# Edge place lookup: accumulating all groups' places in one PSUM bank, and turning them into per-edge columns at the start of phase A

A Trainium2 kernel in raw Bass, reviewed for correctness before it was run.

## The reference

~~~python
import numpy as np
import jax
import jax.numpy as jnp
def _softmax(x, axis=-1):
    return jax.nn.softmax(x, axis=axis)
def _gelu(x):
    return jax.nn.gelu(x, approximate=True)
def _silu(x):
    return jax.nn.silu(x)
def _sigmoid(x):
    return jax.nn.sigmoid(x)
def _layernorm(x, axis=-1, eps=1e-05):
    m = jnp.mean(x, axis=axis, keepdims=True)
    v = jnp.var(x, axis=axis, keepdims=True)
    return (x - m) / jnp.sqrt(v + eps)
def _scatter_add(tgt, idx, src, axis=0):
    return tgt.at[idx].add(src)
def _segment_sum(src, seg, n):
    return jax.ops.segment_sum(src, seg, n)
kernel_name = 'mk_gnn_resnorm_d2_gnn_r64_44184e'
def setup_inputs(seed: int=0):
    np.random.seed(seed)
    _w = jnp.asarray
    def _rec_inputs():
        import jax
        import jax.numpy as jnp
        _gk = jax.random.key(seed)
        x = -0.000202 + 1 * jax.random.normal(jax.random.fold_in(_gk, 1), (100000, 128), jnp.float32)
        src = jax.random.randint(jax.random.fold_in(_gk, 2), (25000,), 0, 100000, jnp.int32)
        dst = jnp.minimum((100000 * jax.random.uniform(jax.random.fold_in(_gk, 3), (25000,)) ** 2.0).astype(jnp.int32), 99999)
        _o = jnp.argsort(dst, stable=True)
        src = src[_o]
        dst = dst[_o]
        return (x, src, dst)
    x, src, dst = _rec_inputs()
    def _L0_gnn_setup():
        import jax, jax.numpy as jnp
        import numpy as np
        N_NODES = 50000
        N_EDGES = 9375
        D_IN = 128
        D_OUT = 128
        key = jax.random.key(seed)
        k1, k2, k3, k4 = jax.random.split(key, 4)
        x = jax.random.normal(k1, (N_NODES, D_IN), dtype=jnp.float32)
        edge_index = jax.random.randint(k2, (2, N_EDGES), 0, N_NODES, dtype=jnp.int64)
        W1 = jax.random.normal(k3, (2 * D_IN, D_OUT), dtype=jnp.float32) * (1.0 / np.sqrt(2 * D_IN))
        b1 = jnp.zeros((D_OUT,), dtype=jnp.float32)
        W2 = jax.random.normal(k4, (D_OUT, D_OUT), dtype=jnp.float32) * (1.0 / np.sqrt(D_OUT))
        b2 = jnp.zeros((D_OUT,), dtype=jnp.float32)
        return {'x': x, 'edge_index': edge_index, 'W1': W1, 'b1': b1, 'W2': W2, 'b2': b2}
    _L0_gnn_all = _L0_gnn_setup()
    _L0_gnn_in = {k: v for k, v in _L0_gnn_all.items() if k in ('W1', 'b1', 'W2', 'b2')}
    del _L0_gnn_all
    def _L1_gnn_setup():
        import jax, jax.numpy as jnp
        import numpy as np
        N_NODES = 50000
        N_EDGES = 12500
        D_IN = 128
        D_OUT = 128
        key = jax.random.key(seed)
        ks = jax.random.split(key, 8)
        x = jax.random.normal(ks[0], (N_NODES, D_IN), dtype=jnp.float32)
        edge_index = jax.random.randint(ks[1], (2, N_EDGES), 0, N_NODES, dtype=jnp.int64)
        s = 1.0 / np.sqrt(D_IN)
        so = 1.0 / np.sqrt(D_OUT)
        W1 = jax.random.uniform(ks[2], (D_IN, D_OUT), jnp.float32, -s, s)
        b1 = jax.random.uniform(ks[3], (D_OUT,), jnp.float32, -s, s)
        W2 = jax.random.uniform(ks[4], (D_OUT, D_OUT), jnp.float32, -so, so)
        b2 = jax.random.uniform(ks[5], (D_OUT,), jnp.float32, -so, so)
        Wres = jax.random.uniform(ks[6], (D_IN, D_OUT), jnp.float32, -s, s)
        bres = jax.random.uniform(ks[7], (D_OUT,), jnp.float32, -s, s)
        return {'x': x, 'edge_index': edge_index, 'W1': W1, 'b1': b1, 'W2': W2, 'b2': b2, 'Wres': Wres, 'bres': bres}
    _L1_gnn_all = _L1_gnn_setup()
    _L1_gnn_in = {k: v for k, v in _L1_gnn_all.items() if k in ('W1', 'b1', 'W2', 'b2', 'Wres', 'bres')}
    del _L1_gnn_all
    return {'x': x, 'src': src, 'dst': dst, 'L0_gnn_W1': _L0_gnn_in['W1'], 'L0_gnn_b1': _L0_gnn_in['b1'], 'L0_gnn_W2': _L0_gnn_in['W2'], 'L0_gnn_b2': _L0_gnn_in['b2'], 'L1_gnn_W1': _L1_gnn_in['W1'], 'L1_gnn_b1': _L1_gnn_in['b1'], 'L1_gnn_W2': _L1_gnn_in['W2'], 'L1_gnn_b2': _L1_gnn_in['b2'], 'L1_gnn_Wres': _L1_gnn_in['Wres'], 'L1_gnn_bres': _L1_gnn_in['bres']}
def reference(x, src, dst, L0_gnn_W1, L0_gnn_b1, L0_gnn_W2, L0_gnn_b2, L1_gnn_W1, L1_gnn_b1, L1_gnn_W2, L1_gnn_b2, L1_gnn_Wres, L1_gnn_bres):
    import jax
    import jax.numpy as jnp
    def _L0_gnn_ref(x, edge_index, W1, b1, W2, b2):
        import jax, jax.numpy as jnp
        import numpy as np
        N_NODES = 50000
        N_EDGES = 9375
        D_IN = 128
        D_OUT = 128
        row, col = (edge_index[0], edge_index[1])
        x_col = x[col]
        feat = jnp.concatenate([x_col, x[row] - x_col], axis=-1)
        h = jax.nn.relu(feat @ W1 + b1)
        messages = h @ W2 + b2
        out = jax.ops.segment_max(messages, col, num_segments=x.shape[0])
        out = jnp.where(jnp.isneginf(out), jnp.zeros_like(out), out)
        return out
    def _L1_gnn_ref(x, edge_index, W1, b1, W2, b2, Wres, bres):
        import jax, jax.numpy as jnp
        import numpy as np
        N_NODES = 50000
        N_EDGES = 12500
        D_IN = 128
        D_OUT = 128
        src = edge_index[0]
        dst = edge_index[1]
        agg = jax.ops.segment_sum(x[src], dst, num_segments=x.shape[0])
        h = x + agg
        h = jnp.maximum(h @ W1 + b1, 0.0) @ W2 + b2
        res = x @ Wres + bres
        return res + h
    edge_index = jnp.stack([src, dst])
    x = _layernorm(x + _L0_gnn_ref(x, edge_index, L0_gnn_W1, L0_gnn_b1, L0_gnn_W2, L0_gnn_b2), axis=-1)
    x = _layernorm(x + _L1_gnn_ref(x, edge_index, L1_gnn_W1, L1_gnn_b1, L1_gnn_W2, L1_gnn_b2, L1_gnn_Wres, L1_gnn_bres), axis=-1)
    return x
_drawn_inputs = setup_inputs
def setup_inputs(seed=0):
    import zlib
    import numpy as np
    out = dict(_drawn_inputs(seed))
    spreads = {'L0_gnn_b1': (0.0, 0.32), 'L0_gnn_b2': (0.0, 0.1)}
    factors = {'L1_gnn_b1': 3.307}
    for name, (base, spread) in spreads.items():
        noise = np.random.default_rng([zlib.crc32(name.encode()), seed]).standard_normal(out[name].shape)
        drawn = base * np.exp(spread * noise) if base else spread * noise
        out[name] = jnp.asarray(drawn.astype(out[name].dtype))
    for name, factor in factors.items():
        out[name] = (out[name] * factor).astype(out[name].dtype)
    return out
~~~

## The kernel before

This version passed the check below.

Parts that the change does not touch are left out, as marked.

~~~python
from contextlib import ExitStack
import concourse.bass as bass
from concourse import mybir
FP32 = mybir.dt.float32
BF16 = mybir.dt.bfloat16
FP16 = mybir.dt.float16
I32 = mybir.dt.int32
ALU = mybir.AluOpType
ACT = mybir.ActivationFunctionType
AX = mybir.AxisListType
P = 128
EPS = 1e-5
TILES = 4
ROWS = TILES * P
SLOTS = 4
BIG = 1 << 21
LOWEST = -3.0e38
PART = 512
def gnn_program(nc, x, src, dst, e_w1, e_b1, e_w2, e_b2, w1, b1, w2, b2, wres, bres, out):
    N, D = x.shape
    E = src.shape[0]
    UNITS = -(-N // ROWS)
    BODIES = UNITS // SLOTS
    assert UNITS == BODIES * SLOTS and N % 32 == 0
    GROUPS = -(-E // ROWS)
    OF_PARITY = [len(range(q, GROUPS, 2)) for q in range(2)]
    ETILES = GROUPS * TILES
    FULL = E // P
    REST = E - FULL * P
    STEPS = GROUPS + 3
    HEAD = 8
    FIRST_A = HEAD + STEPS
    A_STEPS = 4
    A_UNITS = GROUPS // A_STEPS
    BORDER = FIRST_A + A_UNITS
    FIRST_B = BORDER + SLOTS
    FIRST_C = FIRST_B + STEPS
    SRC_FIRST = GROUPS
    LAST = BODIES - 1
    XD_SLOTS = 2 * SLOTS
    FLIGHT = 16
    EARLY = GROUPS // 2 + 1
    assert FIRST_C + SLOTS < UNITS and D == P and N <= PART * PART
    ctx = ExitStack()
    with ctx:
        def sb(name, shape, dt=FP32):
            return ctx.enter_context(nc.sbuf_tensor(name, shape, dt))
        def ps(name):
            return ctx.enter_context(nc.psum_tensor(name, [P, ROWS], FP32))
        def sem(name):
            return ctx.enter_context(nc.semaphore(name))
        def sems(name, n):
            return [sem(f"{name}{i}") for i in range(n)]
        x1e_table = nc.dram_tensor("x1e_table", [2 * GROUPS * ROWS, D], FP32, kind="Internal").ap()
        x1eT_spill = nc.dram_tensor("x1eT_spill", [P, GROUPS * ROWS], FP32, kind="Internal").ap()
        src_dram = nc.dram_tensor("src_dram", [ETILES, P], FP32, kind="Internal").ap()
        mask_dram = nc.dram_tensor("mask_dram", [2, ETILES, P], BF16, kind="Internal").ap()
        ident = sb("ident", [P, P])
        center = sb("center", [P, P])
        raw = sb("raw", [P, 6, P])
        W1A, W1B, EW2, W1R, W2R, RES = range(6)
        wd = sb("wd", [P, P])
        wc1 = sb("wc1", [P, P])
# ... lines 64 to 78 left out
        WHOLE = E // ROWS
        assert WHOLE % SLOTS == 0
        last_dst = sb("last_dst", [1, WHOLE], I32)
        stores_16 = sb("stores_16", [1, WHOLE], I32)
# ... lines 83 to 91 left out
        junk = sb("junk", [P, 2, ROWS])
        edge_rows = sb("edge_rows", [P, ETILES * P])
        xd_early = sb("xd_early", [P, SLOTS, ROWS])
        xsT = sb("xsT", [P, 2, ROWS])
        xdT = sb("xdT", [P, 2, ROWS])
        ehT = sb("ehT", [P, 2, ROWS])
        x1eT = sb("x1eT", [P, 2, ROWS])
        scanT, zT, x1e_rows = shared[:, 0:2, :], shared[:, 2:4, :], shared[:, 4:6, :]
        mask = sb("mask", [P, 2, ROWS], BF16)
        bn_x = sb("bn_x", [P, TILES, 6])
        mv_e = sb("mv_e", [P, 2, 2 * TILES, 2])
        sd_e = sb("sd_e", [P, 2, 2 * TILES])
        rs_e = sb("rs_e", [P, 2, 2 * TILES])
        zsT_sum = scanT
        sumT = xsT
        eh2T = ehT
        src_bc = sb("src_bc", [P, SLOTS, ROWS])
        steps = shared[:, 2:6, :].bitcast(FP16).rearrange("p n (h d) -> p n h d", h=2)
        match = sb("match", [P, 2, ROWS], FP16)
        deltas = sb("deltas", [P, 2, 2, P], FP16)
        first = sb("first", [P, 2])
        place_w = sb("place_w", [P, 4], FP16)
        row_number = sb("row_number", [P, 1], I32)
        src_value, valid = ehT[:, 0, 0:2 * P], ehT[:, 0, 2 * P:4 * P]
        int_parts = ehT[:, 1, :].bitcast(I32).rearrange("p (a n) -> p a n", a=2)
        parts = x1eT[:, 0, :].rearrange("p (a n) -> p a n", a=2)
        parts_above = x1eT[:, 1, :].rearrange("p (a n) -> p a n", a=2)
        places = shared[:, 0, 0:2 * ETILES].rearrange("p (n c) -> p n c", c=2)
        own_row, to_match = shared[:, 1, 0:ETILES], shared[:, 1, ETILES:2 * ETILES]
        psT = ps("psT")
        psH = ps("psH")
        psY = [ps("psY0"), ps("psY1")]
        psE = [ps(f"psE{i}") for i in range(4)]
        s_w = sem("weights_loaded")
        s_i = sem("indices_loaded")
        s_is = sem("src_indices_loaded")
        s_iz = sem("index_pads_written")
        s_last = sem("last_dst_loaded")
        s_c = sem("constants_built")
        s_turn = sem("scatter_turn")
        s_c2 = sem("center_built")
        s_dv = sem("setup_vector_steps")
        s_pe = sem("setup_tensor_steps")
        s_mst = sem("masks_stored")
        s_srcst = sem("src_values_stored")
        s_above = sem("parts_above_loaded")
        s_deltas = sem("deltas_built")
        s_place = sem("places_ready")
        s_rown = sem("row_numbers_written")
        s_own = sem("own_rows_written")
        src_loaded = sems("src_loaded", SLOTS)
        steps_done = sem("steps_done")
        cand_done = sem("cand_done")
        match_done = sem("match_done")
        pos_done = sem("pos_done")
        places_done = sem("places_done")
        x_loaded = sems("x_loaded", SLOTS)
        stored = sems("stored", SLOTS)
        bn1_done = sem("bn1_done")
        var1_done = sem("var1_done")
        x1_done = sem("x1_done")
        t_done = sem("t_done")
        xT_done = sem("xT_done")
        w1_done = sem("w1_done")
        hT_done = sem("hT_done")
        y_done = sem("y_done")
        var2_done = sem("var2_done")
        std_done = sem("std_done")
        rstd_done = sem("rstd_done")
        o_done = sem("o_done")
        landed = sems("indirect_landed", FLIGHT)
        mask_loaded = sems("mask_loaded", 2)
        tx_done = sem("tx_done")
        xsT_done = sem("xsT_done")
        xdT_done = sem("xdT_done")
        eh_done = sem("eh_done")
        ehT_done = sem("ehT_done")
# ... lines 169 to 195 left out
        SRC_IDX_STEP = 2
        WEIGHT_STEPS = SRC_IDX_STEP + 7
        SRC_STEP = WEIGHT_STEPS + 2
        SCAT_STEP = WEIGHT_STEPS + 4
        MASK_STEP = WEIGHT_STEPS + 6
        IDX_STEP = WEIGHT_STEPS + 7
        PARTS_STEP = IDX_STEP + 4
        SETUP_STEPS = PARTS_STEP + 1
        BODY_SHIFT = (SLOTS * ROWS).bit_length() - 1
        assert SLOTS * ROWS == 1 << BODY_SHIFT
        HALF = P * P
        A_ROWS, B_ROWS, Y_ROWS = slice(0, TILES), slice(TILES, 2 * TILES), slice(2 * TILES, 3 * TILES)
# ... lines 208 to 221 left out
        def wait(eng, s, n):
            if n > 0:
                eng.wait_ge(s, n)
        def tiles(ap):
            return ap.rearrange("p (t d) -> p t d", t=TILES)
        def cut(t):
            return slice(t * P, (t + 1) * P)
        def xd_rows(g):
            return (src_bc if g // SLOTS % 2 else xd_early)[:, g % SLOTS, :]
        def group_rows(g):
            return edge_rows[:, g * ROWS:(g + 1) * ROWS]
        def joint(s):
            return slice(0 if s >= 2 else TILES, 2 * TILES if s <= GROUPS else TILES)
        def is_joint(s):
            return 1 <= s <= GROUPS + 1
        def roots_of(n, y=False):
            first = 0 if is_unit(n + 2) else TILES
            last = 3 * TILES if y else 2 * TILES if is_unit(n - 3) else TILES
            return slice(first, last)
        def walk(head, dense, lead_s, step_s, lead_a, step_a, lead_b, step_b, lead_b_early=False):
            for n in range(HEAD):
                head(n)
# ... lines 244 to 261 left out
        def _(sp):
# ... lines 263 to 280 left out
            def store_sources():
                sp.wait_ge(s_dv, SRC_STEP)
                for h in range(2):
                    rows = P if h == 0 else ETILES - P
                    sp.dma_start(src_dram[h * P:h * P + rows, :], src_value[0:rows, cut(h)]).then_inc(s_srcst, 16)
            def store_masks():
                sp.wait_ge(s_dv, MASK_STEP)
# ... lines 288 to 320 left out
            def store_x1e(g):
                if is_group(g):
                    wait(sp, x1e_done, g + 1)
                    sp.dma_start(x1e_table[g * ROWS:(g + 1) * ROWS, :].rearrange("(t p) d -> p t d", p=P),
                                 tiles(x1e_rows[:, g % 2, :])).then_inc(tabled[g % 2], 16)
            def store_own(g):
                if is_group(g):
                    at = (GROUPS + g) * ROWS
                    wait(sp, scaled_done, g + 1)
                    sp.dma_start(x1e_table[at:at + ROWS, :].rearrange("(t p) d -> p t d", p=P),
                                 tiles(group_rows(g))).then_inc(own_tabled[g % 2], 16)
            def spill(g):
                if is_group(g):
                    wait(sp, x1eT_done, g + 1)
                    sp.dma_start(x1eT_spill[:, g * ROWS:(g + 1) * ROWS], x1eT[:, g % 2, :]).then_inc(spilled[g % 2], 16)
            def lead_a():
                sp.wait_ge(match_done, GROUPS)
# ... lines 338 to 346 left out
            def feed_b(g):
                if is_group(g):
# ... lines 349 to 351 left out
                    wait(sp, ye_done, g - 1)
                    sp.dma_start(x1eT[:, g % 2, :], x1eT_spill[:, g * ROWS:(g + 1) * ROWS]).then_inc(x1eT_loaded[g % 2], 16)
            def lead_b():
                for q in range(2):
# ... lines 356 to 387 left out
            sp.dma_start(last_dst[0:1, :], dst[0:WHOLE * ROWS].rearrange("(o g e) -> o g e", o=1, e=ROWS)[:, :, ROWS - 1],
                         allow_slow_non_contiguous=True).then_inc(s_last, 16)
            walk(head, dense, lead_s, step_s, lead_a, step_a, lead_b, step_b, lead_b_early=True)
            for k in range(SLOTS):
                sp.wait_ge(stored[k], 16 * BODIES)
        @block.gpsimd
        def _(pool):
# ... lines 395 to 403 left out
            nc.gpsimd.affine_select(out=center[:, :], in_=center[:, :], compare_op=ALU.not_equal, fill=1.0 - 1.0 / P,
                                    base=0, pattern=[[-1, P]], channel_multiplier=1).then_inc(s_c, 1)
            nc.gpsimd.iota(row_number[:, :], pattern=[[0, 1]], base=0, channel_multiplier=1).then_inc(s_rown, 1)
            nc.gpsimd.iota(idx[:, 3, 0:ETILES], pattern=[[P, ETILES]], base=GROUPS * ROWS,
                           channel_multiplier=1).then_inc(s_own, 1)
            pool.wait_ge(s_dv, SRC_IDX_STEP)
            SRC, DST, SCAT, PLACE = range(4)
            limit = pool.alloc_register("last_row")
            pool.reg_mov(limit, N - 1)
            def gather(to, table, what, t, n):
                if n >= FLIGHT:
                    await_landing(pool, n - FLIGHT)
                nc.gpsimd.indirect_dma_start(to, None, table, bass.IndirectOffsetOnAxis(idx[:, what, t:t + 1], 0)).then_inc(landed[n % FLIGHT], 16)
            def scatter(table, frm, t, n):
                await_landing(pool, n - FLIGHT)
                nc.gpsimd.indirect_dma_start(table, bass.IndirectOffsetOnAxis(idx[:, SCAT, t:t + 1], 0), frm, None,
                                             bounds_check=limit, oob_is_err=False).then_inc(landed[n % FLIGHT], 16)
            def gather_src(g):
                for t in range(TILES):
# ... lines 423 to 440 left out
            for g in range(GROUPS):
                for t in range(TILES):
                    gather(edge_rows[:, cut(g * TILES + t)], x1e_table, PLACE, g * TILES + t, z_number(g) + t)
            def stores_needed(g):
                top = g + SLOTS - 1
# ... lines 446 to 449 left out
            for g in range(GROUPS):
                r = g % SLOTS
                pool.wait_ge(res_done, g + 1)
                if g < WHOLE and r == 0:
                    for k in range(SLOTS):
                        pool.wait_ge(stored[k], count)
# ... lines 456 to 459 left out
                for t in range(TILES):
                    if t == TILES - 1 and r == SLOTS - 1 and g + 1 < WHOLE:
                        count = stores_needed(g + 1)
                    scatter(out, edge_rows[:, cut(g * TILES + t)], g * TILES + t, scatter_number(g) + t)
            for n in range(scatter_number(GROUPS) - FLIGHT, scatter_number(GROUPS)):
                await_landing(pool, n)
        @block.vector
        def _(dve):
# ... lines 468 to 473 left out
            def stats(bn, rows, done):
                for t in range(TILES):
                    last = v.bn_stats(bn[:, t, :], rows[:, cut(t)])
                last.then_inc(done, 1)
            def center_scale(to, rows, mv, rs, done):
                for t in range(TILES):
                    last = v.tensor_scalar(to[:, cut(t)], rows[:, cut(t)], mv[:, t, 0:1], rs[:, t:t + 1],
                                           ALU.subtract, ALU.mult)
                last.then_inc(done, 1)
# ... lines 483 to 486 left out
            def norm1_var(n):
                if is_unit(n):
# ... lines 489 to 491 left out
                    last.then_inc(var1_done, 1)
            def recip(n, y=False):
                part = roots_of(n, y)
                dve.wait_ge(std_done, n + 3)
# ... lines 496 to 503 left out
            def finish(n):
                if is_unit(n):
# ... lines 506 to 509 left out
                    wait(dve, stored[n % SLOTS], 16 * (n // SLOTS))
                    v.tensor_tensor(tiles(o_rows[:, n % SLOTS, :]), tiles(psY[n % 2][:, :]),
                                    rs[:, slot, B_ROWS].unsqueeze(2).broadcast_to([P, TILES, P]),
                                    ALU.mult).then_inc(o_done, 1)
            def dense(n):
                norm1_scale(n + 1)
                norm1_var(n + 2)
                norm1_stats(n + 3)
                recip(n)
                if n >= FIRST_B:
                    finish(n - 3)
            def compare(g):
                if is_group(g):
                    r = g % SLOTS
                    dve.wait_ge(src_loaded[r], 16 * (g // SLOTS + 1))
                    wait(dve, pos_done, g - SLOTS + 1)
                    v.tensor_scalar(steps[:, r, 0, :], src_bc[:, r, :], first[:, 0:1], None, ALU.is_ge)
                    v.tensor_scalar(steps[:, r, 1, :], src_bc[:, r, :], first[:, 1:2], None,
                                    ALU.is_ge).then_inc(steps_done, 1)
            def find(g):
                if is_group(g):
                    q = g % 2
                    dve.wait_ge(cand_done, g + 1)
                    wait(dve, pos_done, g - 1)
                    v.tensor_tensor(match[:, q, :], psE[q][:, :], src_bc[:, g % SLOTS, :],
                                    ALU.is_equal).then_inc(match_done, 1)
            def keep_places(g):
                if is_group(g):
                    dve.wait_ge(pos_done, g + 1)
                    v.tensor_copy(places[:, g * TILES:(g + 1) * TILES, :],
                                  psE[2 + g % 2][:, 0:2 * TILES]
                                  .rearrange("p (n c) -> p n c", c=2)).then_inc(places_done, 1)
            def lead_s():
                dve.wait_ge(s_above, 32)
                v.tensor_tensor(deltas[:, :, :, :].rearrange("p a h j -> p a (h j)"), parts, parts_above,
                                ALU.subtract).then_inc(s_deltas, 1)
            def step_s(s, n):
                compare(s)
                norm1_scale(n + 1)
                find(s - 2)
                norm1_var(n + 2)
                norm1_stats(n + 3)
                recip(n)
                keep_places(s - 3)
            def lead_a():
                dve.wait_ge(places_done, GROUPS)
                dve.wait_ge(s_own, 1)
                v.tensor_copy(own_row, idx[:, 3, 0:ETILES]).then_inc(s_place, 1)
                dve.wait_ge(s_place, 1)
                v.scalar_tensor_tensor(out=to_match, in0=places[:, :, 0], scalar=-float(P), in1=own_row, op0=ALU.add,
                                       op1=ALU.subtract).then_inc(s_place, 1)
                dve.wait_ge(s_place, 2)
                v.tensor_tensor(to_match, to_match, places[:, :, 1], ALU.mult).then_inc(s_place, 1)
                dve.wait_ge(s_place, 3)
                v.tensor_tensor(idx[:, 3, 0:ETILES], to_match, own_row, ALU.add).then_inc(s_place, 1)
                copy_xs(0)
            def copy_xs(g):
                if is_group(g):
                    dve.wait_ge(ts_done, g + 1)
                    wait(dve, eh_done, g - 1)
                    v.tensor_copy(xsT[:, g % 2, :], psE[0][:, :]).then_inc(xsT_done, 1)
            def xs_stats(g):
                if is_group(g):
                    for t in range(TILES):
                        await_landing(dve, src_number(g) + t)
                    stats(bn_x, group_rows(g), bnx_done)
            def xs_var(g):
                if is_group(g):
                    dve.wait_ge(bnx_done, g + 1)
                    for t in range(TILES):
                        last = v.bn_aggr(mv_e[:, (g + 1) % 2, TILES + t, :], bn_x[:, t, :])
                    last.then_inc(varx_done, 1)
            def both_recip(s):
                if is_joint(s):
                    part = joint(s)
                    dve.wait_ge(stde_done, s)
                    v.reciprocal(rs_e[:, s % 2, part], sd_e[:, s % 2, part]).then_inc(rstde_done, 1)
            def scale_z(s):
                g = s - 2
                if is_group(g):
# ... lines 590 to 592 left out
                    wait(dve, tabled[q], 16 * (g // 2))
                    v.tensor_tensor(tiles(x1e_rows[:, q, :]), tiles(psE[3][:, :]),
                                    rs_e[:, s % 2, 0:TILES].unsqueeze(2).broadcast_to([P, TILES, P]),
                                    ALU.mult).then_inc(x1e_done, 1)
# ... lines 597 to 613 left out
            def step_a(s, n, h):
# ... lines 615 to 619 left out
                xs_var(s)
                copy_xs(s + 1)
                if n is not None:
                    if h == 0:
# ... lines 624 to 636 left out
                    v.tensor_tensor_scan(zsT_sum[:, q, :], mask[:, q, :], psE[0][:, :],
                                         0.0 if g == 0 else zsT_sum[:, 1 - q, ROWS - 1:ROWS],
                                         ALU.mult, ALU.add).then_inc(sum_done, 1)
            def add_dst(g):
                if is_group(g):
                    q = g % 2
                    dve.wait_ge(x1eT_loaded[q], 16 * (g // 2 + 1))
                    dve.wait_ge(sum_done, g + 1)
                    wait(dve, we_done, g - 1)
                    v.tensor_tensor(sumT[:, q, :], zsT_sum[:, q, :], x1eT[:, q, :], ALU.add).then_inc(hsum_done, 1)
            def lead_b():
                dve.wait_ge(eh_done, GROUPS)
            def step_b(s, n):
                norm1_scale(n + 1)
                norm1_var(n + 2)
                norm1_stats(n + 3)
                segment_sum(s)
                add_dst(s)
                recip(n, is_group(s - 2))
                finish(n - 3)
            v.memset(eps_col[:, :], EPS)
            v.memset(place_w[:, 1:2], 1.0)
            v.memset(place_w[:, 2:3], float(P))
            v.memset(place_w[:, 3:4], 0.0)
            v.memset(parts_above[0:1, :, 0:P], 0.0)
            dve.wait_ge(s_rown, 1)
            v.tensor_copy(place_w[:, 0:1], row_number[:, :])
            dve.wait_ge(s_is, 16 * 3)
            link(v.tensor_copy(idx_f[:, 0, :, :], idx_in[:, 0, :, :]))
            norm1_stats(0)
            norm1_var(0)
            dve.wait_ge(s_pe, 1)
            link(v.tensor_copy(idx[:, 0, :], psE[0][:, 0:2 * P]))
            assert step[0] == SRC_IDX_STEP
            norm1_stats(1)
            recip(-2)
            norm1_var(1)
            norm1_scale(0)
            recip(-1)
            dve.wait_ge(s_w, 16 * 11)
            dve.wait_ge(s_c, 1)
            v.tensor_tensor(wd[:, :], raw[:, W1A, :], raw[:, W1B, :], ALU.subtract)
            link(v.tensor_tensor(wtmp[:, 0, :], raw[:, RES, :], ident[:, :], ALU.add))
            dve.wait_ge(s_pe, 2)
            v.tensor_copy(wc1[:, :], psE[2][:, 0:P])
            link(v.tensor_copy(wtmp[:, 1:3, :], psE[2][:, P:3 * P].rearrange("p (a b) -> p a b", a=2)))
            link(v.tensor_tensor(brow[:, 2, :], brow[:, 0, :], brow[:, 1, :], ALU.add))
            link(v.reduce_sum(bsum[:, 0:1], brow[:, 2, :], axis=AX.X))
# ... lines 685 to 688 left out
            link(v.scalar_tensor_tensor(out=wcr[:, :], in0=brow[:, 2, :], scalar=1.0 / P, in1=psE[3][:, 0:P],
                                        op0=ALU.mult, op1=ALU.add))
            assert step[0] == WEIGHT_STEPS
            norm1_stats(2)
            def set_sources():
# ... lines 694 to 696 left out
                link(v.tensor_scalar(src_value, idx_f[:, 0, :, :].rearrange("p h e -> p (h e)"), 1.0 / PART, 1.0,
                                     ALU.mult, ALU.add))
                assert step[0] == SRC_STEP
            def set_scatters():
                link(v.tensor_tensor(same[:, :, :], idx_f[:, 1, :, :], idx_f[:, 3, :, :], ALU.is_equal))
                link(v.scalar_tensor_tensor(out=idx_f[:, 2, :, :], in0=same[:, :, :], scalar=float(BIG),
                                            in1=idx_f[:, 2, :, :], op0=ALU.mult, op1=ALU.add))
                assert step[0] == SCAT_STEP
            def set_masks():
                link(v.tensor_tensor(same[:, :, :], idx_f[:, 1, :, :], idx_f[:, 4, :, :], ALU.is_equal))
                v.tensor_scalar(mask_rows[:, 0, :, :], same[:, :, :], 1.0, -LOWEST, ALU.subtract, ALU.mult)
                link(v.tensor_copy(mask_rows[:, 1, :, :], same[:, :, :]))
                assert step[0] == MASK_STEP
            def set_indices():
                dve.wait_ge(s_pe, 4)
                v.tensor_copy(idx[:, 1, :], psE[1][:, 0:2 * P])
                link(v.tensor_copy(idx[:, 2, :], psE[1][:, 2 * P:4 * P]))
                assert step[0] == IDX_STEP
            def set_parts():
                dst_in = idx_in[:, 2, :, :].rearrange("p h e -> p (h e)")
                v.tensor_scalar(int_parts[:, 0, :], dst_in, PART.bit_length() - 1, None, ALU.arith_shift_right)
                link(v.tensor_scalar(int_parts[:, 1, :], dst_in, PART - 1, None, ALU.bitwise_and))
                link(v.tensor_copy(parts, int_parts))
                link(v.tensor_scalar(valid, idx_f[:, 2, :, :].rearrange("p h e -> p (h e)"), float(BIG), None, ALU.is_lt))
                v.scalar_tensor_tensor(out=parts[:, 0, :], in0=parts[:, 0, :], scalar=1.0, in1=valid,
                                       op0=ALU.add, op1=ALU.mult)
                link(v.scalar_tensor_tensor(out=parts[:, 1, :], in0=parts[:, 1, :], scalar=1.0 / PART, in1=valid,
                                            op0=ALU.mult, op1=ALU.mult))
                assert step[0] == PARTS_STEP
            def set_stores():
                dve.wait_ge(s_last, 16)
                link(v.tensor_scalar(stores_16[:, :], last_dst[:, :], BODY_SHIFT, 4, ALU.arith_shift_right,
                                     ALU.logical_shift_left))
                assert step[0] == SETUP_STEPS
            def head(n):
                dense(n)
# ... lines 733 to 744 left out
        def _(act):
# ... lines 746 to 767 left out
            def norm2_var(n):
                if is_unit(n):
                    act.wait_ge(y_done, n + 1)
                    squares(junk[:, 0, :], psY[n % 2], mv[:, (n + 3) % SLOTS, B_ROWS, :], var2_done)
            def root(n, y=False):
                part = roots_of(n, y)
                if is_unit(n + 2):
# ... lines 775 to 839 left out
            def copy_x1eT(g):
                if is_group(g):
                    q = g % 2
                    act.wait_ge(xt_done, g + 1)
                    wait(act, spilled[q], 16 * (g // 2))
                    a.activation(x1eT[:, q, :], psE[1][:, :], ACT.Copy, bias=1.0).then_inc(x1eT_done, 1)
            def lead_a():
                copy_xd(0)
# ... lines 848 to 876 left out
            def finish1(g, n):
                if is_group(g):
                    act.wait_ge(rstd_done, n + 3)
                    for t in range(TILES):
                        at = 2 * TILES + t
                        last = a.activation(edge_rows[:, cut(g * TILES + t)], psE[2 + g % 2][:, cut(t)],
                                            ACT.Copy, scale=rs[:, n % SLOTS, at:at + 1])
                    last.then_inc(res_done, 1)
# ... lines 885 to 898 left out
        def _(pe):
            t_ = nc.tensor
            def transpose4(to, rows, done=None, number=None):
                for t in range(TILES):
                    if number is not None:
                        await_landing(pe, number + t)
                    last = t_.transpose(to[:, cut(t)], rows[:, cut(t)], ident[:, :])
                if done is not None:
                    last.then_inc(done, 1)
            def product_rows(to, h, xt, done):
                for t in range(TILES):
                    t_.matmul(to[:, cut(t)], h[:, cut(t)], wc2[:, :], start=t == 0, stop=False, skip_group_check=True)
                    last = t_.matmul(to[:, cut(t)], xt[:, cut(t)], wcr[:, :], start=False, stop=t == TILES - 1,
                                     skip_group_check=True)
                last.then_inc(done, 1)
            def first_product(n):
                if is_unit(n):
                    pe.wait_ge(xT_done, n + 1)
                    wait(pe, hT_done, n)
                    t_.matmul(psH[:, :], wc1[:, :], xT[:, n % SLOTS, :], start=True, stop=True).then_inc(w1_done, 1)
            def transposed(n):
                if is_unit(n):
# ... lines 921 to 934 left out
            def transpose_indices():
                pe.wait_ge(s_dv, SCAT_STEP)
                for n in range(2):
                    for h in range(2):
                        last = t_.transpose(psE[1][:, cut(2 * n + h)], idx_f[:, 1 + n, h, :], ident[:, :])
                last.then_inc(s_pe, 1)
            def head(n):
                if n > 0:
                    dense(n)
                if n == 2:
                    transpose_indices()
            def lead_s():
                pe.wait_ge(s_dv, IDX_STEP)
                pe.wait_ge(s_deltas, 1)
            def candidates(g):
                if is_group(g):
                    q = g % 2
                    pe.wait_ge(steps_done, g + 1)
                    wait(pe, match_done, g - 1)
                    for a in range(2):
                        for h in range(2):
                            last = t_.matmul(psE[q][:, :], deltas[:, a, h, :], steps[:, g % SLOTS, h, :],
                                             start=a + h == 0, stop=a + h == 2)
                    last.then_inc(cand_done, 1)
            def place(g):
                if is_group(g):
                    q, r = g % 2, g % SLOTS
                    pe.wait_ge(match_done, g + 1)
                    wait(pe, places_done, g - 1)
                    for t in range(TILES):
                        to = psE[2 + q][:, 2 * t:2 * t + 2]
                        t_.matmul(to, match[:, q, cut(t)], place_w[:, 0:2], start=True, stop=False,
                                  skip_group_check=True)
                        t_.matmul(to, steps[:, r, 0, cut(t)], place_w[:, 2:4], start=False, stop=False,
                                  skip_group_check=True)
                        last = t_.matmul(to, steps[:, r, 1, cut(t)], place_w[:, 2:4], start=False, stop=True,
                                         skip_group_check=True)
                    last.then_inc(pos_done, 1)
            def step_s(s, n):
                candidates(s - 1)
                first_half(n)
                second_product(n - 2)
                place(s - 2)
            def transpose_in(g):
                if is_group(g):
                    wait(pe, ehT_done, g)
                    transpose4(psE[0], group_rows(g), ts_done, src_number(g))
                    wait(pe, xdT_done, g)
                    wait(pe, x1eT_done, g - 2)
                    transpose4(psE[1], xd_rows(g), tx_done, dst_number(g))
            def lead_a():
                pe.wait_ge(match_done, GROUPS)
                pe.wait_ge(places_done, GROUPS)
                transpose_in(0)
            def edge_product1(g):
                if is_group(g):
                    q = g % 2
                    pe.wait_ge(xsT_done, g + 1)
                    pe.wait_ge(xdT_done, g + 1)
                    t_.matmul(psE[0][:, :], wd[:, :], xdT[:, q, :], start=True, stop=False)
                    t_.matmul(psE[0][:, :], raw[:, W1B, :], xsT[:, q, :], start=False, stop=True).then_inc(eh_done, 1)
            def edge_product2(g):
                if is_group(g):
                    pe.wait_ge(ehT_done, g + 1)
                    wait(pe, max_done, g)
                    t_.matmul(psE[2][:, :], raw[:, EW2, :], ehT[:, g % 2, :], start=True, stop=True).then_inc(m_done, 1)
            def center_z(g):
                if is_group(g):
                    q = g % 2
                    pe.wait_ge(zT_done, g + 1)
                    wait(pe, x1e_done, g)
                    for t in range(TILES):
                        last = t_.matmul(psE[3][:, cut(t)], zT[:, q, cut(t)], center[:, :], start=t == 0,
                                         stop=t == TILES - 1, skip_group_check=True)
                    last.then_inc(bt_done, 1)
            def transpose_x1e(g):
                if is_group(g):
                    pe.wait_ge(x1e_done, g + 1)
                    pe.wait_ge(xdT_done, min(g + 3, GROUPS))
                    wait(pe, x1eT_done, g)
                    transpose4(psE[1], x1e_rows[:, g % 2, :], xt_done)
            def step_a(s, n, h):
                edge_product2(s - 1)
                edge_product1(s)
                transpose_x1e(s - 2)
                center_z(s - 1)
                transpose_in(s + 1)
                if n is not None:
                    if h == 0:
                        first_product(n - 1)
                    if h == 1:
                        transposed(n)
# ... lines 1027 to 1032 left out
            def edge_product3(g):
                if is_group(g):
                    q = g % 2
                    pe.wait_ge(hsum_done, g + 1)
                    wait(pe, eh2_done, g)
                    t_.matmul(psE[1][:, :], wc1[:, :], sumT[:, q, :], start=True, stop=True).then_inc(we_done, 1)
            def edge_product4(g):
                if is_group(g):
                    q = g % 2
                    pe.wait_ge(eh2_done, g + 1)
                    wait(pe, res_done, g - 1)
                    product_rows(psE[2 + q], eh2T[:, q, :], x1eT[:, q, :], ye_done)
            def lead_b():
                pe.wait_ge(x1eT_done, GROUPS)
# ... lines 1047 to 1055 left out
            for h in range(2):
                last = t_.transpose(psE[0][:, cut(h)], idx_f[:, 0, h, :], ident[:, :])
            last.then_inc(s_pe, 1)
            transposed(0)
            pe.wait_ge(s_w, 16 * 11)
            pe.wait_ge(s_dv, SRC_IDX_STEP + 1)
            t_.matmul(psE[2][:, 0:P], center[:, :], raw[:, W1R, :], start=True, stop=True)
            t_.matmul(psE[2][:, P:2 * P], wtmp[:, 0, :], center[:, :], start=True, stop=True)
            t_.transpose(psE[2][:, 2 * P:3 * P], raw[:, W2R, :], ident[:, :]).then_inc(s_pe, 1)
            pe.wait_ge(s_dv, SRC_IDX_STEP + 2)
            t_.matmul(psE[3][:, 0:P], wtmp[:, 1, :], center[:, :], start=True, stop=True)
            t_.matmul(psE[3][:, P:2 * P], wtmp[:, 2, :], center[:, :], start=True, stop=True).then_inc(s_pe, 1)
            pe.wait_ge(s_dv, WEIGHT_STEPS)
            walk(head, dense, lead_s, step_s, lead_a, step_a, lead_b, step_b)
_INS = ["x", "src", "dst", "L0_gnn_W1", "L0_gnn_b1", "L0_gnn_W2", "L0_gnn_b2", "L1_gnn_W1", "L1_gnn_b1",
        "L1_gnn_W2", "L1_gnn_b2", "L1_gnn_Wres", "L1_gnn_bres"]
def kernel(**inputs):
    import numpy as np
    import concourse.bacc as bacc
    from concourse.bass_utils import run_bass_kernel_spmd
    nc = bacc.Bacc("TRN2", target_bir_lowering=False, num_devices=1)
    arrays, args = {}, []
    for name in _INS:
        a = np.ascontiguousarray(inputs[name])
        arrays[f"in_{name}"] = a
        args.append(nc.dram_tensor(f"in_{name}", a.shape, mybir.dt.from_np(a.dtype), kind="ExternalInput").ap())
    shape = inputs["x"].shape
    args.append(nc.dram_tensor("out_0", shape, FP32, kind="ExternalOutput").ap())
# ... lines 1084 to 1087 left out
~~~

## The change

The place step used twelve small two-column matmuls per group, and the vector engine evacuated each group's result. The new version uses three 512-column matmuls per group. A sliding window over a mostly zero `place_w` steers group g's place and match count to rows 2g and 2g+1 of `psE[2]`, so all 49 groups accumulate in one bank. `lead_a` copies the bank out once, transposes it through `psE[3]`, and scatters it into `places` in the old order. This removes the per-group PSUM handshake and many small instructions.

~~~diff
--- before.py
+++ after.py
@@ -38,8 +38,11 @@
     SRC_FIRST = GROUPS
     LAST = BODIES - 1
     XD_SLOTS = 2 * SLOTS
     FLIGHT = 16
+    PAIR_AT = 2 * GROUPS - 2
+    WINDOW = PAIR_AT + P
+    assert 2 * GROUPS <= P
     EARLY = GROUPS // 2 + 1
     assert FIRST_C + SLOTS < UNITS and D == P and N <= PART * PART
     ctx = ExitStack()
     with ctx:
@@ -109,16 +112,17 @@
         steps = shared[:, 2:6, :].bitcast(FP16).rearrange("p n (h d) -> p n h d", h=2)
         match = sb("match", [P, 2, ROWS], FP16)
         deltas = sb("deltas", [P, 2, 2, P], FP16)
         first = sb("first", [P, 2])
-        place_w = sb("place_w", [P, 4], FP16)
+        place_w = sb("place_w", [P, 2, WINDOW], FP16)
         row_number = sb("row_number", [P, 1], I32)
         src_value, valid = ehT[:, 0, 0:2 * P], ehT[:, 0, 2 * P:4 * P]
         int_parts = ehT[:, 1, :].bitcast(I32).rearrange("p (a n) -> p a n", a=2)
         parts = x1eT[:, 0, :].rearrange("p (a n) -> p a n", a=2)
         parts_above = x1eT[:, 1, :].rearrange("p (a n) -> p a n", a=2)
         places = shared[:, 0, 0:2 * ETILES].rearrange("p (n c) -> p n c", c=2)
         own_row, to_match = shared[:, 1, 0:ETILES], shared[:, 1, ETILES:2 * ETILES]
+        place_rows = x1eT[:, 1, :]
         psT = ps("psT")
         psH = ps("psH")
         psY = [ps("psY0"), ps("psY1")]
         psE = [ps(f"psE{i}") for i in range(4)]
@@ -143,8 +147,10 @@
         steps_done = sem("steps_done")
         cand_done = sem("cand_done")
         match_done = sem("match_done")
         pos_done = sem("pos_done")
+        rows_kept = sem("place_rows_kept")
+        rows_turned = sem("place_rows_turned")
         places_done = sem("places_done")
         x_loaded = sems("x_loaded", SLOTS)
         stored = sems("stored", SLOTS)
         bn1_done = sem("bn1_done")
@@ -532,14 +538,8 @@
                     dve.wait_ge(cand_done, g + 1)
                     wait(dve, pos_done, g - 1)
                     v.tensor_tensor(match[:, q, :], psE[q][:, :], src_bc[:, g % SLOTS, :],
                                     ALU.is_equal).then_inc(match_done, 1)
-            def keep_places(g):
-                if is_group(g):
-                    dve.wait_ge(pos_done, g + 1)
-                    v.tensor_copy(places[:, g * TILES:(g + 1) * TILES, :],
-                                  psE[2 + g % 2][:, 0:2 * TILES]
-                                  .rearrange("p (n c) -> p n c", c=2)).then_inc(places_done, 1)
             def lead_s():
                 dve.wait_ge(s_above, 32)
                 v.tensor_tensor(deltas[:, :, :, :].rearrange("p a h j -> p a (h j)"), parts, parts_above,
                                 ALU.subtract).then_inc(s_deltas, 1)
@@ -549,11 +549,17 @@
                 find(s - 2)
                 norm1_var(n + 2)
                 norm1_stats(n + 3)
                 recip(n)
-                keep_places(s - 3)
             def lead_a():
-                dve.wait_ge(places_done, GROUPS)
+                dve.wait_ge(pos_done, GROUPS)
+                v.tensor_copy(place_rows, psE[2][:, :]).then_inc(rows_kept, 1)
+                copy_xs(0)
+                dve.wait_ge(rows_turned, 1)
+                v.tensor_copy(places.rearrange("p (g t) c -> p t g c", t=TILES),
+                              tiles(psE[3][:, :])[:, :, 0:2 * GROUPS]
+                              .rearrange("p t (g c) -> p t g c", c=2)).then_inc(places_done, 1)
+                dve.wait_ge(places_done, 1)
                 dve.wait_ge(s_own, 1)
                 v.tensor_copy(own_row, idx[:, 3, 0:ETILES]).then_inc(s_place, 1)
                 dve.wait_ge(s_place, 1)
                 v.scalar_tensor_tensor(out=to_match, in0=places[:, :, 0], scalar=-float(P), in1=own_row, op0=ALU.add,
@@ -561,9 +567,8 @@
                 dve.wait_ge(s_place, 2)
                 v.tensor_tensor(to_match, to_match, places[:, :, 1], ALU.mult).then_inc(s_place, 1)
                 dve.wait_ge(s_place, 3)
                 v.tensor_tensor(idx[:, 3, 0:ETILES], to_match, own_row, ALU.add).then_inc(s_place, 1)
-                copy_xs(0)
             def copy_xs(g):
                 if is_group(g):
                     dve.wait_ge(ts_done, g + 1)
                     wait(dve, eh_done, g - 1)
@@ -654,14 +659,14 @@
                 add_dst(s)
                 recip(n, is_group(s - 2))
                 finish(n - 3)
             v.memset(eps_col[:, :], EPS)
-            v.memset(place_w[:, 1:2], 1.0)
-            v.memset(place_w[:, 2:3], float(P))
-            v.memset(place_w[:, 3:4], 0.0)
+            v.memset(place_w[:, :, :], 0.0)
+            v.memset(place_w[:, 0, PAIR_AT + 1:PAIR_AT + 2], 1.0)
+            v.memset(place_w[:, 1, PAIR_AT:PAIR_AT + 1], float(P))
             v.memset(parts_above[0:1, :, 0:P], 0.0)
             dve.wait_ge(s_rown, 1)
-            v.tensor_copy(place_w[:, 0:1], row_number[:, :])
+            v.tensor_copy(place_w[:, 0, PAIR_AT:PAIR_AT + 1], row_number[:, :])
             dve.wait_ge(s_is, 16 * 3)
             link(v.tensor_copy(idx_f[:, 0, :, :], idx_in[:, 0, :, :]))
             norm1_stats(0)
             norm1_var(0)
@@ -958,18 +963,15 @@
                     last.then_inc(cand_done, 1)
             def place(g):
                 if is_group(g):
                     q, r = g % 2, g % SLOTS
+                    window = slice(PAIR_AT - 2 * g, PAIR_AT - 2 * g + P)
                     pe.wait_ge(match_done, g + 1)
-                    wait(pe, places_done, g - 1)
-                    for t in range(TILES):
-                        to = psE[2 + q][:, 2 * t:2 * t + 2]
-                        t_.matmul(to, match[:, q, cut(t)], place_w[:, 0:2], start=True, stop=False,
-                                  skip_group_check=True)
-                        t_.matmul(to, steps[:, r, 0, cut(t)], place_w[:, 2:4], start=False, stop=False,
-                                  skip_group_check=True)
-                        last = t_.matmul(to, steps[:, r, 1, cut(t)], place_w[:, 2:4], start=False, stop=True,
-                                         skip_group_check=True)
+                    t_.matmul(psE[2][:, :], place_w[:, 0, window], match[:, q, :], start=g == 0, stop=False,
+                              skip_group_check=True)
+                    for h in range(2):
+                        last = t_.matmul(psE[2][:, :], place_w[:, 1, window], steps[:, r, h, :], start=False,
+                                         stop=g == GROUPS - 1 and h == 1, skip_group_check=True)
                     last.then_inc(pos_done, 1)
             def step_s(s, n):
                 candidates(s - 1)
                 first_half(n)
@@ -983,10 +985,11 @@
                     wait(pe, x1eT_done, g - 2)
                     transpose4(psE[1], xd_rows(g), tx_done, dst_number(g))
             def lead_a():
                 pe.wait_ge(match_done, GROUPS)
-                pe.wait_ge(places_done, GROUPS)
                 transpose_in(0)
+                pe.wait_ge(rows_kept, 1)
+                transpose4(psE[3], place_rows, rows_turned)
             def edge_product1(g):
                 if is_group(g):
                     q = g % 2
                     pe.wait_ge(xsT_done, g + 1)
@@ -1001,8 +1004,9 @@
             def center_z(g):
                 if is_group(g):
                     q = g % 2
                     pe.wait_ge(zT_done, g + 1)
+                    pe.wait_ge(places_done, 1)
                     wait(pe, x1e_done, g)
                     for t in range(TILES):
                         last = t_.matmul(psE[3][:, cut(t)], zT[:, q, cut(t)], center[:, :], start=t == 0,
                                          stop=t == TILES - 1, skip_group_check=True)
~~~

## The check

The check is the build for the chip, then a run in the instruction-level simulator with its race detector on. The run must end, and the outputs must be finite and agree with the reference within bounds. The ways it can end:

A. it passes
B. a data race: two accesses to the same memory (SBUF, PSUM or DRAM) that nothing orders, a PSUM bank conflict among them
C. a semaphore race: a wait that different increments can meet, or an increment or clear that is not ordered with a wait and can change what the wait sees
D. deadlock or hang: instructions wait on each other for ever, whether the build finds the cycle, the simulator stops, or the run times out
E. NaN or inf turns up in an output or on the way
F. wrong values: finite, but they differ from the reference by more than the check allows
G. a read of memory that was never written or still holds another tile's data, or an access out of bounds
H. the build refuses the kernel: no space, an operand or instruction that the hardware rules do not allow, or a check of the builder such as low-precision accumulation
I. the chip stops the program with an error

## The review, before the run

**Numbers.** E = 25000 gives GROUPS = 49, ETILES = 196, PAIR_AT = 96 and WINDOW = 224. The assertion `2 * GROUPS <= P` holds, since 98 ≤ 128.

**Window.** For group g the slice starts at 96−2g, so table columns 96 and 97 land on output rows 2g and 2g+1. At g=0 it covers 96..223, and at g=48 it covers 0..127. Both lie inside the table, and the full memset leaves nothing unwritten. Row 2g receives row·match + 128·(steps0+steps1), and row 2g+1 receives the match count. These are the two columns the old code made.

**Accumulation in `psE[2]`.**
- Only `start=g == 0` clears the bank. In the Trainium skill's PSUM page, a first matmul clears the written-bits of its bank, and later matmuls without it add.
- `candidates` uses `psE[0]` and `psE[1]`, and no visible step of this phase writes `psE[2]`. The setup use of the bank ends before `lead_s` waits for `IDX_STEP`.
- M = 128, so all 128 partitions are written. Rows 98..127 are zero, so the later full-bank copy reads defined data.
- Operands are 0/1 times integers in fp16. Sums are at most about 32900, exact in fp32, and other groups add exact zeros.

**Reuse of `match` and `steps`.** `find(g)` still waits `pos_done >= g-1`, and `compare(g)` waits `g-3`. `pos_done` rises once per group, on the last of the three matmuls. Dropping the `places_done` wait in `place` is right, because nothing drains the bank between groups.

**Handoff in `lead_a`.**
- DVE waits `pos_done >= 49`, copies `psE[2]` to `place_rows` and raises `rows_kept`.
- PE runs `transpose_in(0)`, waits `rows_kept`, then transposes into `psE[3]` and raises `rows_turned`.
- DVE's `copy_xs(0)` needs only `ts_done`, which PE raises without any DVE step from `lead_a`. No cycle appears.
- DVE now also waits behind group 0's destination gathers through PE order. Those need no `s_place` in the visible code.

**Bank reuse.** `edge_product2(0)` overwrites `psE[2]` after PE has passed `rows_kept`. `center_z` overwrites `psE[3]` after the added `pe.wait_ge(places_done, 1)`. `places_done` now reaches 1 and every visible wait asks for 1. A wait for 49 in an omitted part would hang.

**`place_rows = x1eT[:, 1, :]`.** The last reader of `parts_above` is the deltas step, ordered through `s_deltas` and `pos_done`. The next writer is ACT's `copy_x1eT(1)`, which waits for `xt_done` = 2. PE raises that after reading `place_rows`.

**Layout.** The transpose gives `psE[3][e, t*128 + 2g + c]`. The copy maps it to `places[e, 4g+t, c]`. Both sides are [128, 4, 49, 2], three free dimensions, 392 elements in `shared[:, 0, :]`. The copy is followed by a self-wait on `places_done` before `places` is read. The four `s_place` increments are unchanged. Scan writes over `places` and `own_row` come later on the same engine, after those waits.

**Space.** `place_w` grows from 8 to 896 bytes per partition. The rest reuses buffers. The omitted allocations prevent an exact total, and SBUF looks fairly full.

**Least trusted place.** Setup now writes the same bytes twice on DVE. `v.memset(place_w[:, :, :], 0.0)` is followed by two one-column memsets inside it, then by the `row_number` copy, with no `link` or self-wait between. The old columns were disjoint. If the detector demands a semaphore for same-engine write-after-write, this is a race. The separate halves of `junk` hint at such caution. Against that, the engine issues in order. The hazard the Trainium skill's VectorE page measures is a read after a write, and none occurs here inside DVE. PE reads `place_w` only after `s_dv` reaches `IDX_STEP`, many DVE instructions later. The final values are therefore determined by program order.

Chances: A 0.60, B 0.23, C 0.01, D 0.05, E 0.01, F 0.03, G 0.02, H 0.04, I 0.01.

Forecast: A

## The result

The version failed with a data race.

~~~text
RaceCondition: Single-core race (core 0)
WRITE(place_w) without proper synchronization with prior op WRITE(place_w) which is DVE instruction #2, but this WRITE is only synchronized with DVE instructions through #0.
Prior Instruction I-4609 : DVE Memset out=[dt.uint32@place_w_set:[[224, 128], [1, 224]]] mode=Const constant=0 
Current Instruction I-4610 : DVE Memset out=[dt.float16@place_w_set+97:[[448, 128], [1, 1]]] mode=Const constant=15360 
~~~

## The repair

A later version passed the same check. Against the failing version:

~~~diff
--- before.py
+++ after.py
@@ -654,21 +654,24 @@
             def step_b(s, n):
                 norm1_scale(n + 1)
                 norm1_var(n + 2)
                 norm1_stats(n + 3)
                 segment_sum(s)
                 add_dst(s)
                 recip(n, is_group(s - 2))
                 finish(n - 3)
             v.memset(eps_col[:, :], EPS)
-            v.memset(place_w[:, :, :], 0.0)
+            v.memset(place_w[:, 0, 0:PAIR_AT], 0.0)
             v.memset(place_w[:, 0, PAIR_AT + 1:PAIR_AT + 2], 1.0)
+            v.memset(place_w[:, 0, PAIR_AT + 2:WINDOW], 0.0)
+            v.memset(place_w[:, 1, 0:PAIR_AT], 0.0)
             v.memset(place_w[:, 1, PAIR_AT:PAIR_AT + 1], float(P))
+            v.memset(place_w[:, 1, PAIR_AT + 1:WINDOW], 0.0)
             v.memset(parts_above[0:1, :, 0:P], 0.0)
             dve.wait_ge(s_rown, 1)
             v.tensor_copy(place_w[:, 0, PAIR_AT:PAIR_AT + 1], row_number[:, :])
             dve.wait_ge(s_is, 16 * 3)
             link(v.tensor_copy(idx_f[:, 0, :, :], idx_in[:, 0, :, :]))
             norm1_stats(0)
             norm1_var(0)
             dve.wait_ge(s_pe, 1)
             link(v.tensor_copy(idx[:, 0, :], psE[0][:, 0:2 * P]))
~~~

## Why

The fault is in the setup code of the vector engine:

- `v.memset(place_w[:, :, :], 0.0)`
- `v.memset(place_w[:, 0, PAIR_AT + 1:PAIR_AT + 2], 1.0)`

The first writes every byte of the table. The second writes one column inside it again. Both run on the vector engine, and no semaphore wait or `link` stands between them.

The numbers in the message match these lines. E = 25000 gives GROUPS = 49, so PAIR_AT is 96 and WINDOW is 224. The table has 2 × 224 = 448 fp16 elements per partition. The zero memset appears as 224 uint32 words per partition, which are the same bytes. The current instruction writes fp16 at offset +97, which is `PAIR_AT + 1` in half 0. Its constant 15360 is 0x3C00, the fp16 bit pattern of 1.0.

The message says that the second write is only synchronized "through #0", while the earlier write is "DVE instruction #2". The detector therefore does not count position in the engine's queue as order between two writes of the same bytes. It wants a wait on the earlier instruction's completion, and none was issued. In the printed code the zero memset is the second vector instruction, after `v.memset(eps_col[:, :], EPS)`. That fits #2, although the omitted lines before it keep the count from being certain.

The report stops at the first pair, but two more overlaps have the same shape:

- `v.memset(place_w[:, 1, PAIR_AT:PAIR_AT + 1], float(P))` rewrites column 96 of half 1.
- `v.tensor_copy(place_w[:, 0, PAIR_AT:PAIR_AT + 1], row_number[:, :])` rewrites column 96 of half 0. The wait before it, `dve.wait_ge(s_rown, 1)`, is met by the GPSIMD iota and says nothing about the memset.

No run shows these two reported separately.

The version before the change wrote columns 0, 1, 2 and 3 of `place_w` once each, so it had no such pair. It passed.

The repair replaces the whole-table memset with four pieces. Half 0 now has zeros in 0:96, 1.0 in 97, zeros in 98:224, and column 96 written only by the `row_number` copy. Half 1 has zeros in 0:96, 128 in 96, and zeros in 97:224. Every element is still written, and each exactly once. This is a cure: no two writes share a byte, so no order between them is needed.

The split removes all three overlaps. Leaving out column 97 alone would keep the overlaps at column 96. The two nonzero memsets and the `row_number` copy are unchanged.

The repair touches nothing outside these lines, and the repaired version passes. The accumulation in `psE[2]`, the transpose into `psE[3]`, the sliding window and the moved waits therefore had no part in the failure. A self-wait after the full memset, before the first rewrite, should also order the pairs (not run).

The evidence does not settle whether the failing version's values would have been right, since the run ended at the race report.

## On a chip

Nothing shown settles whether this write-after-write does harm on a chip. The VectorE page of the Trainium skill says the drain between vector instructions is not a data-visibility fence, but the same-engine hazard it measured is a read after a write. If the zeros did land last, the code shows the cost: the weights at column 96 or 97 would be lost and the places computed from them would be wrong.

## The review in hindsight

The review found the cause. It named the setup memsets as the place of least trust, quoted the right line, noted that no `link` or self-wait stood between the writes, and saw that the old columns were disjoint. It then chose A, with 0.23 on B.

The step that went wrong is the conclusion drawn from "Against that, the engine issues in order", which is true in itself: "The final values are therefore determined by program order." That argues about final values, while the check includes a race detector that asks whether a completed wait orders the two accesses. The review stated this condition, "If the detector demands a semaphore for same-engine write-after-write", and left it open in favour of passing.

The printed code pointed the other way. The vector engine waits on its own increments between dependent steps, as in `dve.wait_ge(s_place, 1)` and in the change's own `dve.wait_ge(places_done, 1)`. Those are read-after-write cases, but they show that queue order alone is not relied on between those steps. Apart from the changed setup of `place_w`, nothing printed showed one vector write landing on bytes that another had just written without such a wait.

The rest of the review held: with only the memsets split, the version passed.

## What to carry to other kernels

When a buffer changes from separately written columns to "clear everything, then patch a few", list which bytes are now written twice and look for a completion wait between the writes, even on one engine. The detector here did not accept instruction order on the vector engine as order between two writes. Either make the pieces disjoint so that they cover the buffer once, as the passing repair does, or wait on the clear. A wait on a semaphore that another engine raises without having waited for the clear, such as `s_rown`, does not cover the clear.
